# A change to a kernel

A Trainium2 kernel in Tile. Each change is traced through the code before it is run; then its result is given, and at the end why.

## The kernel

This version passes the check below.

~~~python
from contextlib import ExitStack
import concourse.bass as bass
import concourse.tile as tile
from concourse import mybir
from concourse.masks import make_identity
from concourse._compat import with_exitstack
F32 = mybir.dt.float32
AF = mybir.ActivationFunctionType
ALU = mybir.AluOpType
AX = mybir.AxisListType
P = 128
EPS = 1e-5
@with_exitstack
def tile_transformer_block(ctx: ExitStack, tc: tile.TileContext, a: dict, out: bass.AP):
    nc = tc.nc
    x, cond = a["x"], a["ctx_768"]
    w = {k[len("L0_xattn_"):]: v for k, v in a.items() if k.startswith("L0_xattn_")}
    B, S, D = x.shape
    T, DC = cond.shape[1:]
    DA = w["sa_wq"].shape[1]
    DF = w["ff_w2"].shape[0]
    DH = 64
    NPAIR = DA // (2 * DH)
    HP = NPAIR // 2
    NT = S // P
    GT = 4
    NG = NT // GT
    NC = D // P
    HR = P // 2
    NH = D // HR
    CC = DC // 2
    KP = T // 2
    KB = 32
    NB = -(-T // KB)
    VC = 2 * P
    HB = 512
    QG = 2 * KB
    TP = NB * KB
    NM = P // QG
    QH = S // 2
    GH = QH // QG
    NK = HB // KB
    TG = HB // T
    NF = DF // P
    SH = GH // 2
    TF = 2
    LAG = SH // 2
    scale = DH ** -0.5
    const = ctx.enter_context(tc.tile_pool(name="const", bufs=1))
    one = ctx.enter_context(tc.tile_pool(name="one", bufs=1))
    wpool = ctx.enter_context(tc.tile_pool(name="w", bufs=1))
    p2 = ctx.enter_context(tc.tile_pool(name="p2", bufs=2))
    small = ctx.enter_context(tc.tile_pool(name="small", bufs=4))
    pt_ = ctx.enter_context(tc.tile_pool(name="pt", bufs=2))
    pp_ = ctx.enter_context(tc.tile_pool(name="pp", bufs=6))
    ps_s = ctx.enter_context(tc.tile_pool(name="ps_s", bufs=2, space=bass.MemoryType.PSUM))
    ps_m = ctx.enter_context(tc.tile_pool(name="ps_m", bufs=2, space=bass.MemoryType.PSUM))
    ps_o = ctx.enter_context(tc.tile_pool(name="ps_o", bufs=2, space=bass.MemoryType.PSUM))
    def mm_tile(name):
        return ps_m.tile([P, HB], F32, tag="mm", name=name)
    def sum_tile(name):
        return ps_o.tile([P, HB], F32, tag="po", name=name)
    xt = {
        (b, g): const.tile([P, GT, D], F32, tag=f"x{b}{g}", name=f"x{b}{g}")
        for b in range(B) for g in range(NG)
    }
    def load_x(queue, b, t):
        queue.dma_start(
            out=xt[b, t // GT][:, t % GT:t % GT + 2, :],
            in_=x[b, t * P:(t + 2) * P, :].rearrange("(t p) d -> p t d", p=P),
        )
    names = ["ln1_g", "ln1_b", "ln2_g", "ln2_b", "ln3_g", "ln3_b", "ff_b1"]
    twice = names[:4]
    n_of = {n: w[n].shape[0] // (HR if n in twice else P) for n in names}
    n_rows = sum(n_of.values())
    cols = const.tile([P, n_rows], F32, tag="cols", name="cols")
    row_of, r = {}, 0
    for n in names:
        k = n_of[n]
        row_of[n] = r
        if n.startswith("ln1"):
            n_cols = r + k
        r += k
    rows = pp_.tile([n_rows - n_cols, P], F32, tag="P", name="rows")
    for t in range(0, NT // 2, 2):
        load_x(nc.sync, 0, t)
        load_x(nc.scalar, 0, NT // 2 + t)
    for n in names[:2]:
        for r0 in range(0, P, HR):
            (nc.scalar if n == names[0] else nc.sync).dma_start(
                out=cols[r0:r0 + HR, row_of[n]:row_of[n] + NH],
                in_=w[n].rearrange("(r p) -> p r", p=HR),
            )
    bias = {}
    def load_bias(n):
        bias[n] = one.tile([P, D], F32, tag="bias", name=n)
        nc.sync.dma_start(out=bias[n], in_=w[n].partition_broadcast(P))
    def load_rows(pool, tag, name, src, p, queue=nc.sync):
        c = src.shape[0] // p
        t = pool.tile([p, c, src.shape[1]], F32, tag=tag, name=name)
        queue.dma_start(out=t, in_=src.rearrange("(c p) f -> p c f", p=p))
        return t
    def load_slice(name, c0, n, p):
        own = w[name][:, c0:c0 + n]
        if p != HR:
            return load_rows(wpool, name[3:], f"{name}_{c0}", own, p)
        t = wpool.tile(
            [P, NH, n], F32, tag=name[3:], name=f"{name}_{c0}", bufs=2 if name[3:] == "wq" else 1)
        for r0 in range(0, P, HR):
            nc.sync.dma_start(out=t[r0:r0 + HR], in_=own.rearrange("(c p) f -> p c f", p=HR))
        return t
    wsl, wo = {}, {}
    def load_weights(kind, pr, what):
        if kind == "sa" or what == "q" or what == "k":
            wsl[kind, pr, what] = load_slice(
                f"{kind}_w{what}", pr * P, P, HR if kind == "sa" or what == "q" else CC)
        elif pr % 2 == 0:
            wsl[kind, pr, what] = load_slice(f"{kind}_w{what}", pr * P, VC, CC)
    def load_out(kind):
        wo[kind] = load_rows(const, "wo", kind + "_wo", w[kind + "_wo"], P)
    def load_ahead_parts():
        wo["sa"] = const.tile([P, NPAIR, D], F32, tag="wo", name="sa_wo")
        def tile_of_x(t):
            nc.sync.dma_start(
                out=xt[B - 1, t // GT][:, t % GT, :], in_=x[B - 1, t * P:(t + 1) * P, :])
        def chunk(i):
            nc.sync.dma_start(out=wo["sa"][:, i, :], in_=w["sa_wo"][i * P:(i + 1) * P, :])
        return ([lambda t=t: tile_of_x(t) for t in tile_order("sa")],
                [lambda i=i: chunk(i) for i in range(NPAIR)])
    for what in "qkv":
        load_weights("sa", 0, what)
    for n in names[2:]:
        own = rows[row_of[n] - n_cols:row_of[n] - n_cols + n_of[n], :]
        p = HR if n in twice else P
        for f in range(0, P, p):
            nc.sync.dma_start(out=own[:, f:f + p], in_=w[n].rearrange("(r p) -> r p", p=p))
    cn = []
    for b in range(B):
        cn.append(pp_.tile([KP, 2, DC], F32, tag="P", name=f"cn{b}"))
        nc.sync.dma_start(out=cn[b], in_=cond[b].rearrange("(t p) d -> p t d", p=KP))
    load_bias("sa_bo")
    power = const.tile([P, 2], F32, tag="power", name="power")
    nc.gpsimd.memset(power, -0.5)
    ident = const.tile([P, P], F32, tag="ident", name="ident")
    make_identity(nc, ident)
    ctxT = const.tile([CC, 2, B * TP], F32, tag="ctxT", name="ctxT")
    nc.gpsimd.memset(ctxT, 0.0)
    def turn_rows():
        pt = spare["bank"]("p_rows")
        nc.tensor.transpose(
            pt[:, :n_rows - n_cols], rows, ident[:n_rows - n_cols, :n_rows - n_cols]
        )
        return lambda: nc.scalar.copy(cols[:, n_cols:], pt[:, :n_rows - n_cols])
    def turn_context(b):
        pc = spare["bank"](f"pc{b}")
        for c in range(2):
            for i in range(2):
                nc.tensor.transpose(
                    pc[:CC, c * T + i * KP:c * T + (i + 1) * KP],
                    cn[b][:, i, c * CC:(c + 1) * CC], ident[:KP, :KP],
                )
        return lambda: nc.scalar.copy(
            ctxT[:, :, b * TP:b * TP + T], pc[:CC, :2 * T].rearrange("p (c k) -> p c k", c=2)
        )
    hT, vs, qk, oT = {}, {}, {}, {}
    spare = {"bank": mm_tile, "out": mm_tile}
    added = set()
    def norm_pieces(kind, b, first=False):
        ln = {"sa": "ln1", "ca": "ln2", "ff": "ln3"}[kind]
        g0, b0 = row_of[ln + "_g"], row_of[ln + "_b"]
        st = {}
        nh = NC if kind == "ff" else NH
        order = tile_order(kind)
        def stats(t):
            if t == 0:
                st["hT"] = hT[kind, b] = p2.tile(
                    [P, nh, NC * S // nh], F32, tag="hT", name=f"hT_{ln}_{b}")
            if t % 2 == 0:
                st["mv", t] = small.tile([P, 2, 2], F32, tag="mv", name=f"mv_{ln}_{b}_{t}")
            s6 = small.tile([P, 6], F32, tag="st", name=f"st_{ln}_{b}_{t}")
            nc.vector.bn_stats(s6, xt[b, order[t] // GT][:, order[t] % GT, :])
            nc.vector.bn_aggr(st["mv", t // 2 * 2][:, t % 2, :], s6)
        def deviation(t):
            mv = st["mv", t]
            var = small.tile([P, 2], F32, tag="var", name=f"var_{ln}_{b}_{t}")
            (nc.vector if first else nc.gpsimd).tensor_scalar(
                var, mv[:, :, 1], EPS, 1.0, op0=ALU.add, op1=ALU.mult
            )
            rstd = small.tile([P, 2], F32, tag="rstd", name=f"rstd_{ln}_{b}_{t}")
            nc.gpsimd.tensor_tensor(rstd, var, power, ALU.pow)
            st["rstd", t] = rstd
        def normalize(t):
            rstd = st["rstd", t]
            off = small.tile([P, 2], F32, tag="off", name=f"off_{ln}_{b}_{t}")
            nc.vector.scalar_tensor_tensor(
                off, st["mv", t][:, :, 0], -1.0, rstd, op0=ALU.mult, op1=ALU.mult
            )
            pool, tag = (one, "xn") if narrow(kind, b) and not first else (pp_, "P")
            xn = pool.tile([P, nh, 2, D // nh], F32, tag=tag, name=f"xn_{ln}_{b}_{t}")
            st["xn", t] = xn
            for i in range(2):
                xs = xt[b, order[t + i] // GT][:, order[t + i] % GT, :]
                xs, own = xs.rearrange("p (c d) -> p c d", c=nh), xn[:, :, i, :]
                if kind == "ca" and not narrow(kind, b) or first and i == 1:
                    nc.gpsimd.tensor_scalar(
                        own, xs, rstd[:, i:i + 1], off[:, i:i + 1], op0=ALU.mult, op1=ALU.add)
                else:
                    nc.scalar.activation(
                        own, xs, AF.Identity, bias=off[:, i:i + 1], scale=rstd[:, i:i + 1])
        def turn(t):
            n = 2 if first else 1
            bank = mm_tile if first and t == 2 else spare["bank"]
            ph = [bank(f"ph_{ln}_{b}_{t}_{i}") for i in range(n)]
            for i in range(2 * D // P):
                nc.tensor.transpose(
                    ph[i * n * P // (2 * D)][:, i % (2 * D // P // n) * P:][:, :P],
                    st["xn", t].rearrange("p c i d -> p (c i d)")[:, i * P:(i + 1) * P], ident)
            def store():
                k = NC * 2 * P // nh
                for c in range(nh):
                    own = st["hT"][:, c, t // 2 * k:(t // 2 + 1) * k]
                    turned = ph[c * n // nh][:, c % (nh // n) * k:][:, :k]
                    gain, shift = cols[:, g0 + c:g0 + c + 1], cols[:, b0 + c:b0 + c + 1]
                    if first and c < nh // 2:
                        nc.vector.tensor_scalar(
                            own, turned, gain, shift, op0=ALU.mult, op1=ALU.add
                        )
                    else:
                        nc.scalar.activation(own, turned, AF.Identity, bias=shift, scale=gain)
            return store
        return (
            [lambda t=t: stats(t) for t in range(NT)],
            *([lambda t=t, f=f: f(t) for t in range(0, NT, 2)] for f in (deviation, normalize, turn)),
        )
    def tile_order(kind):
        if kind == "ff":
            return list(range(NT))
        return [t for i in range(NT // 2) for t in (i, NT // 2 + i)]
    def narrow(kind, b):
        return kind == "sa" or kind == "ca" and b < B - 1
    def add_biases(kind, b):
        bo = {"sa": "sa_bo", "ca": "ca_bo", "ff": "ff_b2"}[kind]
        def add(t):
            xs = xt[b, t // GT][:, t % GT, :]
            nc.gpsimd.tensor_tensor(xs, xs, bias[bo], ALU.add)
        later.extend(lambda t=t: add(t) for t in range(NT))
        if b == B - 1 and kind != "ff":
            later.append(lambda: load_bias({"sa": "ca_bo", "ca": "ff_b2"}[kind]))
    def norm_beside(kind, b):
        after = {"sa": None, "ca": "sa", "ff": "ca"}[kind]
        stats, deviation, normalize, turn = norm_pieces(kind, b)
        n = 1 if narrow(kind, b) else 2
        lag = {}
        for fns, first in ((turn, 3), (stats, 0), (deviation, 1), (normalize, 2)):
            for i, fn in enumerate(fns):
                t = i if fns is stats else 2 * i + 1
                lag.setdefault(first + t // n, []).append((fn, fns is turn))
        for k in range(NT // n + 3):
            tiles = tile_order(kind)[k * n:(k + 1) * n]
            needs = [(after, b, half, t) for half in range(2) for t in tiles if after]
            def step(fns=lag[k]):
                done = [fn() for fn, _ in fns]
                return next((fn for fn in done if fn), None)
            side.append((any(turns for _, turns in lag[k]), needs, step))
        if not narrow(kind, b):
            side.append((False, (), lambda: add_biases(kind, b)))
    def two_banks(name):
        return [mm_tile(f"{name}_{r}") for r in range(2)]
    def project_both(pq, wt, h, m, t0=0, n=S // 2, at=0):
        for c in range(NH):
            for f in range(0, P, m):
                for r in range(2):
                    own = slice(r * HR, (r + 1) * HR)
                    nc.tensor.matmul(
                        pq[r][f:f + m, at:at + n], lhsT=wt[own, c, f:f + m],
                        rhs=h[own, c, t0:t0 + n], start=(c == 0), stop=(c == NH - 1),
                        tile_position=(r * HR, f),
                    )
    def take_both(dst, pq, mul=None, t0=0, n=S // 2, shared=False):
        for r in range(2):
            k0, own = r * S // 2 + t0, pq[r][:, :n]
            if mul is not None:
                if shared and r:
                    nc.vector.tensor_scalar(
                        dst[:, k0:k0 + n], own, mul, 1.0, op0=ALU.mult, op1=ALU.mult)
                else:
                    nc.scalar.activation(dst[:, k0:k0 + n], own, AF.Copy, scale=mul)
                continue
            dk = dst.rearrange("p (h n j) -> p n h j", h=2, j=KB)[:, k0 // QG:(k0 + n) // QG]
            own = own.rearrange("p (n h j) -> p n h j", h=2, j=KB)
            if shared and r:
                nc.vector.tensor_copy(dk, own)
            else:
                nc.scalar.copy(dk, own)
    def project_self_values(v, pv, wt, h, i0, n):
        for i in range(i0, i0 + n):
            for c in range(NH):
                for r in range(2):
                    own = slice(r * HR, (r + 1) * HR)
                    nc.tensor.matmul(
                        pv[r][:, i * P:(i + 1) * P], lhsT=h[own, c, i * P:(i + 1) * P],
                        rhs=wt[own, c, :], start=(c == 0), stop=(c == NH - 1),
                        tile_position=(r * HR, 0),
                    )
        def store():
            tiles = [slice(r * GT + i0, r * GT + i0 + n) for r in range(2)]
            for r in range(2):
                nc.scalar.copy(
                    v[:, tiles[r], 0, :],
                    pv[r][:, i0 * P:(i0 + n) * P].rearrange("p (t d) -> p t d", d=P))
            if i0 + n == GT:
                nc.sync.dma_start(out=v[:QG, :, 1, :], in_=v[QG:, :, 0, :])
                nc.sync.dma_start(out=v[QG:, :, 1, :], in_=v[:QG, :, 0, :])
        return store
    def costing(n, fn):
        fn.banks = n
        return fn
    def self_unit(b, pr):
        qk["sa", b, pr] = (
            p2.tile([P, S], F32, tag="QT", name=f"q_sa{b}_{pr}"),
            p2.tile([P, S], F32, tag="KT", name=f"k_sa{b}_{pr}"),
            pt_.tile([P, NT, 2, P], F32, tag="V", name=f"v_sa{b}_{pr}"),
        )
    def self_queries(b, pr, m=KB, t0=0):
        pq = two_banks(f"pq_sa{b}_{pr}")
        project_both(pq, wsl["sa", pr, "q"], hT["sa", b], m, t0, S // 2 - t0)
        return lambda: take_both(qk["sa", b, pr][0], pq, scale, t0, S // 2 - t0)
    def self_pieces(b, pr, parts=1):
        def q():
            self_unit(b, pr)
            return self_queries(b, pr)
        def k():
            pk = two_banks(f"pk_sa{b}_{pr}")
            project_both(pk, wsl["sa", pr, "k"], hT["sa", b], KB)
            return lambda: take_both(qk["sa", b, pr][1], pk)
        return [costing(2, q), costing(2, k)] + value_pieces(b, pr, parts)
    def value_pieces(b, pr, parts):
        n = GT // parts
        return [
            costing(2, lambda i=i: project_self_values(
                qk["sa", b, pr][2], two_banks(f"pv_sa{b}_{pr}_{i}"), wsl["sa", pr, "v"],
                hT["sa", b], i * n, n))
            for i in range(parts)
        ]
    def out_piece(kind, b, half, t):
        o = oT[kind, b, half]
        py = spare["out"](f"py_{kind}{b}_{half}_{t}")
        for i in range(HP):
            nc.tensor.matmul(
                py[:, :D], lhsT=o[:, i, t * P:(t + 1) * P], rhs=wo[kind][:, half * HP + i, :],
                start=(i == 0), stop=(i == HP - 1),
            )
        xs = xt[b, t // GT][:, t % GT, :]
        def add():
            nc.vector.tensor_tensor(xs, py[:, :D], xs, ALU.add)
            added.add((kind, b, half, t))
        add.adds = True
        return add
    def scores(u, q, k, g):
        sc = ps_s.tile([P, 2, HB], F32, tag="s", name=f"s_{u}")
        for a4 in range(4):
            a2, h = divmod(a4, 2)
            for j in range(2):
                r = slice(j * DH, (j + 1) * DH)
                c = g * QG + a2 * KB
                nc.tensor.matmul(
                    sc[a4 * KB:(a4 + 1) * KB, j, :], lhsT=q[r, c:c + KB],
                    rhs=k[r, h * HB:(h + 1) * HB], start=True, stop=True,
                    tile_position=(j * DH, a4 * KB),
                )
        return sc
    def exponents(u, sc, st, i):
        pr = pp_.tile([P, 2, HB], F32, tag="P", name=f"p_{u}")
        for j in range(2):
            nc.scalar.activation(
                pr[:, j, :], sc[:, j, :], AF.Exp, bias=st[:, 0, 0, i, j:j + 1],
                accum_out=st[:, 0, 1, i, j:j + 1],
            )
        return pr
    def exchange(st):
        for a4 in range(4):
            o4 = a4 ^ 1
            nc.sync.dma_start(
                out=st[a4 * KB:(a4 + 1) * KB, 1], in_=st[o4 * KB:(o4 + 1) * KB, 0]
            )
    def join(u, st):
        dd = small.tile([P, 2, 4], F32, tag="dd", name=f"dd_{u}")
        neg = st[:, :, 0].rearrange("p s i j -> p s (i j)")
        nc.gpsimd.tensor_tensor(dd[:, 0, :], neg[:, 1, :], neg[:, 0, :], ALU.subtract)
        nc.gpsimd.tensor_tensor(dd[:, 1, :], neg[:, 0, :], neg[:, 1, :], ALU.subtract)
        nc.gpsimd.tensor_scalar(dd, dd, 0.0, 1.0, op0=ALU.min, op1=ALU.mult)
        ee = small.tile([P, 2, 4], F32, tag="ee", name=f"ee_{u}")
        nc.scalar.activation(ee, dd, AF.Exp)
        zz = small.tile([P, 2, 4], F32, tag="zz", name=f"zz_{u}")
        nc.gpsimd.tensor_tensor(zz, ee, st[:, :, 1].rearrange("p s i j -> p s (i j)"), ALU.mult)
        den = small.tile([P, 4], F32, tag="den", name=f"den_{u}")
        nc.gpsimd.tensor_tensor(den, zz[:, 0, :], zz[:, 1, :], ALU.add)
        return ee, den
    def weigh(po, v, pT, t):
        for e in range(2):
            for a2 in range(2):
                r = slice(a2 * QG, (a2 + 1) * QG)
                n = 2 * t + (e ^ a2)
                for j in range(2):
                    nc.tensor.matmul(
                        po[a2][j * DH:(j + 1) * DH, :QH // 2],
                        lhsT=v[r, t, e, j * DH:(j + 1) * DH], rhs=pT[r, j * NK + n, :],
                        start=(t == 0 and e == 0), stop=(t == NT - 1 and e == 1),
                        tile_position=(a2 * QG, j * DH),
                    )
    work, outs = [], []
    side, lates = [], []
    drain = []
    stores, adds = [], []
    later = []
    def run(piece):
        done = piece()
        if done is not None:
            (adds if getattr(done, "adds", False) else stores).append(done)
    def flush(queue):
        for fn in queue:
            fn()
        queue.clear()
    def run_work(n, n_side, bank=None, n_sum=0):
        while n > 0 and work:
            n -= work[0].banks
            run(work.pop(0))
        for _ in range(min(n_side, len(side))):
            needs_bank, needs, fn = side[0]
            if needs_bank and not bank and n <= 0 or not added.issuperset(needs):
                break
            if needs_bank and not bank:
                n -= 1
            spare["bank"] = bank or mm_tile
            run(fn)
            side.pop(0)
        for i in range(min(max(n, 0) + n_sum, len(outs))):
            spare["out"] = mm_tile if i < n else sum_tile
            run(outs.pop(0))
    def out_pieces(kind, b, half, tiles):
        outs.extend(lambda t=t: out_piece(kind, b, half, t) for t in tiles)
    units = [(b, pr) for b in range(B) for pr in range(NPAIR)]
    NU = len(units)
    SA = 2 * SH * NU
    joins, groups, halves = [], [], {}
    def scale_groups(u, st, members):
        ee, den = join(u, st)
        def reciprocals():
            rd = small.tile([P, 4], F32, tag="rd", name=f"rd_{u}")
            nc.vector.reciprocal(rd, den)
            for i, pr in enumerate(members):
                for j in range(2):
                    c = 2 * i + j
                    nc.gpsimd.tensor_scalar(
                        pr[:, j, :], pr[:, j, :], rd[:, c:c + 1], ee[:, 0, c:c + 1],
                        op0=ALU.mult, op1=ALU.mult,
                    )
                groups.append(pr)
        return reciprocals
    def turn_groups(p):
        h, g = divmod(p, SH)
        if g == 0:
            halves[h] = pt_.tile([P, 2 * NK, QH // 2], F32, tag="pT", name=f"pT_{h}")
        for i in range(2):
            c = (2 * g + i) * KB
            nc.vector.transpose(
                halves[h][:, :, c:c + KB], groups.pop(0).rearrange("p j (n k) -> p (j n) k", k=KB)
            )
    def self_values(h, part):
        b, pr = units[h // 2]
        if part == 0:
            halves[h, "po"] = [sum_tile(f"po_{h}_{a2}") for a2 in range(2)]
            if pr % HP == 0 and h % 2 == 0:
                oT["sa", b, pr // HP] = pt_.tile([P, HP, S], F32, tag="oT", name=f"o_sa{b}_{pr}")
        po = halves[h, "po"]
        for t in range(NT // 2 * part, NT // 2 * (part + 1)):
            weigh(po, qk["sa", b, pr][2], halves[h], t)
        if part == 0:
            return None
        dst = oT["sa", b, pr // HP][:, pr % HP, (h % 2) * QH:(h % 2 + 1) * QH]
        def store():
            for a2 in range(2):
                nc.scalar.copy(
                    dst.rearrange("p (g a i) -> p g a i", a=2, i=KB)[:, :, a2, :],
                    po[a2][:, :QH // 2].rearrange("p (g i) -> p g i", i=KB),
                )
        return store
    def self_first(p):
        b, pr = units[p // (2 * SH)]
        g = p % (2 * SH)
        q, k, _ = qk["sa", b, pr]
        st = small.tile([P, 2, 2, 2, 2], F32, tag="st8", name=f"st_{p}")
        sc = [scores(f"{p}_{i}", q, k, 2 * g + i) for i in range(2)]
        for i in range(2):
            nc.vector.tensor_reduce(st[:, 0, 0, i, :], sc[i], AX.X, ALU.max, negate=True)
        def then():
            members = [exponents(f"{p}_{i}", sc[i], st, i) for i in range(2)]
            late = scale_groups(*joins.pop(0)) if joins else None
            exchange(st)
            joins.append((p, st, members))
            return late
        return then
    held = []
    def self_beside(ui):
        parts = 2 if 0 < ui < HP else 1
        nxt = self_pieces(*units[ui + 1], parts) if ui + 1 < NU else cross_pieces(*units[0])
        if ui + 1 < NU:
            work.extend(nxt)
        else:
            work.extend(nxt[:1])
            held.extend(nxt[1:])
        if ui >= HP:
            ob, oh = divmod((ui - HP) // HP, 2)
            t0 = (ui % HP) * 2
            out_pieces("sa", ob, oh, tile_order("ca")[t0:t0 + 2])
        if ui == 1:
            norm_beside("sa", 1)
        if ui in (HP, HP + 2):
            add_biases("sa", (ui - HP) // 2)
        if ui == NPAIR + 1:
            norm_beside("ca", 0)
    def load_ahead(p):
        ui, n = divmod(p, 2 * SH)
        for what in "qkv":
            at = {"q": 2, "k": 3, "v": 2 * SH - 1}[what] + 3 * (ui == 0 and what != "v")
            if n != at:
                continue
            if ui + 2 < NU:
                load_weights("sa", units[ui + 2][1], what)
            elif ui + 2 == NU or what == "q":
                load_weights("ca", units[ui + 2 - NU][1], what)
        if p >= SA - 2:
            load_weights("ca", units[1][1] if p == SA - 2 else units[2][1], "kq"[p - SA + 2])
    CG = [(t, min(TG, NT - t)) for t in range(0, NT, TG)]
    CA = len(CG) * NU
    crossed, pTc = {}, {}
    def cross_queries(b, pr, m=P, t0=0, n=S // 2):
        if t0 == 0:
            qk["ca", b, pr] = (
                p2.tile([P, S], F32, tag="QT", name=f"q_ca{b}_{pr}"),
                p2.tile([P, S], F32, tag="KT", name=f"k_ca{b}_{pr}"),
            )
        pq = two_banks(f"pq_ca{b}_{pr}_{t0}")
        project_both(pq, wsl["ca", pr, "q"], hT["ca", b], m, t0, n)
        return lambda: take_both(qk["ca", b, pr][0], pq, scale, t0, n)
    def cross_keys(b, pr, bank=mm_tile):
        pk = bank(f"pk_ca{b}_{pr}")
        for c in range(2):
            nc.tensor.matmul(
                pk[:, :T], lhsT=wsl["ca", pr, "k"][:, c, :],
                rhs=ctxT[:, c, b * TP:b * TP + T], start=(c == 0), stop=(c == 1),
            )
        return lambda: nc.scalar.copy(qk["ca", b, pr][1][:, :T], pk[:, :T])
    def context_values(b, pr):
        v = vs["ca", b, pr // 2] = pt_.tile([P, NM + 2, VC], F32, tag="V", name=f"v_ca{b}_{pr}")
        nc.vector.memset(v[:, NM:, :], 0.0)
        pv = mm_tile(f"pv_ca{b}_{pr}")
        for n, k0 in enumerate((0, TP - P)):
            for c in range(2):
                nc.tensor.matmul(
                    pv[:, n * VC:(n + 1) * VC], lhsT=ctxT[:, c, b * TP + k0:b * TP + k0 + P],
                    rhs=wsl["ca", pr, "v"][:, c, :], start=(c == 0), stop=(c == 1),
                )
        last = P // KB - 1
        def store():
            for n in range(NM):
                own = slice(n * QG, (n + 1) * QG)
                nc.scalar.copy(v[own, n, :], pv[own, :VC])
            nc.scalar.copy(v[last * KB:, NM + last % 2, :], pv[last * KB:, VC:])
            later.insert(0, lambda: [
                nc.sync.dma_start(
                    out=v[(1 - n) * QG:(2 - n) * QG, n, :], in_=v[n * QG:(n + 1) * QG, n, :])
                for n in range(NM)
            ])
            later.insert(1, lambda: [
                nc.sync.dma_start(
                    out=v[a4 * KB:(a4 + 1) * KB, NM + a4 % 2, :],
                    in_=v[last * KB:, NM + last % 2, :])
                for a4 in range(last)
            ])
        return store
    def cross_pieces(b, pr):
        return [costing(2, lambda: cross_queries(b, pr, KB)), costing(1, lambda: cross_keys(b, pr)),
                costing(1, lambda: context_values(b, pr))]
    def cross_first(c):
        ui, n = divmod(c, len(CG))
        b, pr = units[ui]
        t0, nt = CG[n]
        q, k = qk["ca", b, pr]
        k = k[:, :T]
        sc = ps_s.tile([P, 2, HB], F32, tag="s", name=f"sc_{c}")
        for i in range(nt):
            for j in range(2):
                r = slice(j * DH, (j + 1) * DH)
                nc.tensor.matmul(
                    sc[:, j, i * T:(i + 1) * T], lhsT=q[r, (t0 + i) * P:(t0 + i + 1) * P],
                    rhs=k[r, :], start=True, stop=True,
                )
        neg = small.tile([P, 2, 4], F32, tag="zz", name=f"neg_{c}")
        nc.vector.tensor_reduce(
            neg[:, :, :nt], sc[:, :, :nt * T].rearrange("p j (i k) -> p j i k", k=T), AX.X, ALU.max,
            negate=True,
        )
        def then():
            pr_ = pp_.tile([P, 2, TG, NB * KB], F32, tag="P", name=f"p_{c}")
            nc.gpsimd.memset(pr_[:, :, :, T:], 0.0)
            den = small.tile([P, 2, TG], F32, tag="den", name=f"den_{c}")
            for j in range(2):
                for i in range(nt):
                    nc.scalar.activation(
                        pr_[:, j, i, :T], sc[:, j, i * T:(i + 1) * T], AF.Exp,
                        bias=neg[:, j, i:i + 1], accum_out=den[:, j, i:i + 1],
                    )
            def late():
                rden = small.tile([P, 2, TG], F32, tag="rden", name=f"rden_{c}")
                nc.vector.reciprocal(rden[:, :, :nt], den[:, :, :nt])
                for j in range(2):
                    for i in range(nt):
                        nc.gpsimd.tensor_scalar(
                            pr_[:, j, i, :T], pr_[:, j, i, :T], rden[:, j, i:i + 1], 1.0,
                            op0=ALU.mult, op1=ALU.mult,
                        )
                crossed[c] = pr_
            return late
        return then
    def cross_turn(c):
        ui, n = divmod(c, len(CG))
        t0, nt = CG[n]
        pr_ = crossed.pop(c)
        for j in range(2):
            nc.vector.transpose(
                pTc["ring"][:, ui % 3, :, j, t0 * KB:(t0 + nt) * KB].rearrange(
                    "p n (i q) -> p i n q", q=KB),
                pr_[:, j, :nt, :].rearrange("p i (n k) -> p i n k", k=KB),
            )
    def cross_regroup(c):
        ui, n = divmod(c - len(CG) - 2, len(CG))
        if n != 0 or not 0 <= ui < NU:
            return
        for a2 in range(2):
            for a4 in range(P // KB):
                half, e = divmod(a4, 2)
                own = slice(a4 * KB, (a4 + 1) * KB)
                src = slice((2 * half + a2) * KB, (2 * half + a2 + 1) * KB)
                blocks = pTc["ring"][src, ui % 3, :2 * NM].rearrange("p (m e) j q -> p m e (j q)", e=2)
                nc.sync.dma_start(
                    out=pTc["pairs"][own, a2].rearrange("p m j q -> p m (j q)"), in_=blocks[:, :, e])
    def cross_values(ui, a2):
        b, pr = units[ui]
        v, v0 = vs["ca", b, pr // 2], pr % 2 * P
        if a2 == 0 and pr % HP == 0:
            oT["ca", b, pr // HP] = pt_.tile([P, HP, S], F32, tag="oT", name=f"o_ca{b}_{pr}")
        quarters = (a2, 2 + a2)
        po = {a4: (mm_tile if a2 else sum_tile)(f"poc_{ui}_{a4}") for a4 in quarters}
        for m in range(NM + 1):
            for a4 in quarters:
                r0 = a4 // 2 * QG
                r = slice(r0, r0 + QG)
                for j in range(2):
                    nc.tensor.matmul(
                        po[a4][j * DH:(j + 1) * DH, :NT * KB],
                        lhsT=v[r, m + a2 * (m == NM), v0 + j * DH:v0 + (j + 1) * DH],
                        rhs=pTc["pairs"][r, a2, m, j] if m < NM else
                        pTc["ring"][r, ui % 3, NB - 1, j, :],
                        start=(m == 0), stop=(m == NM),
                        tile_position=(r0, j * DH),
                    )
        dst = oT["ca", b, pr // HP][:, pr % HP, :].rearrange(
            "p (t a q) -> p t a q", a=P // KB, q=KB)
        def store():
            for a4 in quarters:
                nc.vector.tensor_copy(
                    dst[:, :, a4, :], po[a4][:, :NT * KB].rearrange("p (t q) -> p t q", q=KB)
                )
        return store
    def cross_beside(ui):
        if ui + 1 < NU:
            for what in "kv" if ui else "":
                load_weights("ca", units[ui + 1][1], what)
        if ui == 2:
            norm_beside("ca", B - 1)
        if ui > HP + 1:
            ob, oh = divmod((ui - HP - 2) // HP, 2)
            t0 = ((ui - HP - 2) % HP) * 2
            out_pieces("ca", ob, oh, (t0, t0 + 1))
        if ui == NU - 3:
            norm_beside("ff", 0)
    def cross_drain(c):
        n = c - 2
        if 0 <= n < CA:
            cross_turn(n)
    def cross_weigh(c):
        ui, n = divmod(c - 2 * len(CG) - 2, len(CG))
        if n == 0 and 0 <= ui < NU:
            for part in range(2):
                run(lambda: cross_values(ui, part))
            flush(stores)
    NBL = NT // TF
    FF = B * NBL * NF
    gated, sums = [], {}
    def hold_gated():
        wf = pt_.tile([P, 2 * NK, QH // 2], F32, tag="pT", name="wf").rearrange("p a b -> p (a b)")
        n1, n2 = NC * 2 * DF, NF * D
        w1 = wf[:, :n1].rearrange("p (c f) -> p c f", c=NC)
        w2 = wf[:, n1:n1 + n2].rearrange("p (f d) -> p f d", f=NF)
        pTc["pairs"] = wf[:, n1 + n2:n1 + n2 + 2 * NM * 2 * NT * KB].rearrange(
            "p (a m j q) -> p a m j q", a=2, m=NM, j=2)
        def part1(c, f):
            nc.sync.dma_start(out=w1[:, c, f:f + HB], in_=w["ff_w1"][c * P:(c + 1) * P, f:f + HB])
        def part2(f):
            nc.sync.dma_start(
                out=w2[:, f:f + 2, :],
                in_=w["ff_w2"][f * P:(f + 2) * P, :].rearrange("(f p) d -> p f d", p=P),
            )
        parts = [lambda c=c, f=f: part1(c, f) for c in range(NC) for f in range(0, 2 * DF, HB)]
        parts.extend(lambda f=f: part2(f) for f in range(0, NF, 2))
        return w1, w2, parts
    def gate_slot(k):
        blk, f = divmod(k, NF)
        b, t0 = divmod(blk * TF, NT)
        b1 = row_of["ff_b1"]
        h = hT["ff", b]
        if f == 0:
            sums[blk, "u"] = pt_.tile([P, NF, TF * P], F32, tag="V", name=f"u{blk}")
        pa = ps_s.tile([P, 2, HB], F32, tag="s", name=f"pa{k}")
        for half in (1, 0):
            for c in range(NC):
                nc.tensor.matmul(
                    pa[:, half, :TF * P],
                    lhsT=w1[:, c, half * DF + f * P:half * DF + (f + 1) * P],
                    rhs=h[:, c, t0 * P:(t0 + TF) * P], start=(c == 0), stop=(c == NC - 1),
                )
        gate = pp_.tile([P, TF * P], F32, tag="P", name=f"gate{k}")
        nc.scalar.activation(
            gate, pa[:, 1, :TF * P], AF.Gelu, bias=cols[:, b1 + NF + f:b1 + NF + f + 1]
        )
        nc.vector.scalar_tensor_tensor(
            sums[blk, "u"][:, f, :], pa[:, 0, :TF * P], cols[:, b1 + f:b1 + f + 1], gate,
            op0=ALU.add, op1=ALU.mult,
        )
        gated.append(k)
    def sum_slot():
        k = gated.pop(0)
        blk, f = divmod(k, NF)
        b, t0 = divmod(blk * TF, NT)
        if f == 0:
            sums[blk] = [sum_tile(f"pf{blk}_{i}") for i in range(TF)]
        for i in range(TF):
            nc.tensor.matmul(
                sums[blk][i][:, :D], lhsT=sums[blk, "u"][:, f, i * P:(i + 1) * P], rhs=w2[:, f, :],
                start=(f == 0), stop=(f == NF - 1),
            )
        if f < NF - 1:
            return None
        def store():
            n = TF if blk < B * NBL - 1 else 1
            for i in range(0, TF, n):
                for t in range(t0 + i, t0 + i + n):
                    xs = xt[b, t // GT][:, t % GT, :]
                    nc.vector.tensor_tensor(xs, sums[blk][t - t0][:, :D], xs, ALU.add)
                t = t0 + i
                (nc.scalar if i else nc.sync).dma_start(
                    out=out[b, t * P:(t + n) * P, :].rearrange("(t p) d -> p t d", p=P),
                    in_=xt[b, t // GT][:, t % GT:t % GT + n, :],
                )
        return store
    with tc.manual_schedule():
        stats, deviation, normalize, turn = norm_pieces("sa", 0, True)
        spare["bank"] = sum_tile
        def emit(*pieces):
            for piece in pieces:
                run(piece)
            flush(stores)
        self_unit(*units[0])
        own = [ps_s.tile([P, 2, HB], F32, tag="s", name=f"first_{r}") for r in range(2)]
        banks = {"q": [own[r][:, 0, :] for r in range(2)], "k": [own[r][:, 1, :] for r in range(2)]}
        def part(what, i):
            at = banks[what] if i < 2 else banks["k2"]
            project_both(at, wsl["sa", 0, what], hT["sa", 0], P, i * P, P, i % 2 * P)
        def take(what, i):
            at = banks[what] if i < 2 else banks["k2"]
            take_both(qk["sa", 0, 0]["qk".index(what)], at, scale if what == "q" else None,
                      i * P, 2 * P, shared=True)
        for _ in range(27):
            nc.tensor.transpose(own[0][:, 1, :P], ident, ident)
        emit(stats[0], stats[1], deviation[0])
        emit(stats[2], stats[3], normalize[0], deviation[1], stats[4], normalize[1])
        copies = [turn[0](), turn[1]()]
        copies[0]()
        part("q", 0)
        part("k", 0)
        emit(stats[5], deviation[2])
        copies[1]()
        emit(stats[6], normalize[2], stats[7], deviation[3])
        copies = turn[2]()
        part("q", 1)
        emit(normalize[3])
        copies()
        part("k", 1)
        copies = turn[3]()
        banks["k2"] = two_banks("first_k")
        part("k", 2)
        copies()
        take("q", 0)
        take("k", 0)
        part("k", 3)
        take("k", 2)
        tiles, chunks = load_ahead_parts()
        later.append(lambda: load_weights("sa", units[1][1], "k"))
        later.append(lambda: load_weights("sa", units[1][1], "q"))
        later.extend(tiles + chunks)
        side.append((True, (), turn_rows))
        side.extend((True, (), lambda b=b: turn_context(b)) for b in range(B))
        work.append(costing(2, lambda: self_queries(*units[0], P, 2 * P)))
        work.extend(value_pieces(*units[0], 2))
        for p in range(SA):
            if p % (2 * SH) == 0:
                self_beside(p // (2 * SH))
            if p == SA - SH:
                work.extend(held)
                held.clear()
            if p == LAG + 1:
                load_weights("sa", units[1][1], "v")
            then = self_first(p)
            flush(stores)
            late = then()
            if p >= LAG:
                turn_groups(p - LAG)
            flush(adds)
            if late:
                late()
            if later and (p < 2 * SH * HP or p % (2 * SH) in (2, 4, 6)):
                later.pop(0)()
            load_ahead(p)
            h, hg = divmod(p, SH)
            if h == 0 or hg < LAG:
                run_work(2 if p < SA - SH else 1, h % 2 or h == 0, sum_tile)
            else:
                run(lambda: self_values(h - 1, hg - LAG))
        for c in range(CA):
            if c == 0:
                pTc["ring"] = pt_.tile(
                    [P, 2 * NK, QH // 2], F32, tag="pT", name="pT_ca"
                ).rearrange("p a b -> p (a b)")[:, :3 * 2 * NB * NT * KB].rearrange(
                    "p (u n j q) -> p u n j q", u=3, n=NB, j=2)
            if c == SH + 1:
                out_pieces("sa", B - 1, 1, tile_order("ca"))
                outs.append(lambda: load_out("ca"))
            if c == SH + 1:
                w1, w2, parts = hold_gated()
                add_biases("ca", 0)
                others = later[:] + [lambda: None] * (len(parts) - len(later))
                later[:] = [fn for pair in zip(parts, others) for fn in pair] + others[len(parts):]
            if c % len(CG) == 0:
                cross_beside(c // len(CG))
            elif c % len(CG) == 1 and len(CG) < c < CA - 2 * len(CG):
                load_weights("ca", units[c // len(CG) + 2][1], "q")
            ui, n = divmod(c, len(CG))
            nxt = units[ui + 1] if ui + 1 < NU else None
            flush(adds)
            then = cross_first(c)
            flush(stores)
            if c == 1:
                turn_groups(SA - 2)
            elif c == LAG + 1:
                turn_groups(SA - 1)
            flush(drain)
            flush(lates)
            lates.append(then())
            if c == 1:
                drain.append(scale_groups(*joins.pop(0)))
            cross_drain(c)
            if ui == 0:
                if n == 1:
                    run(lambda: cross_queries(*nxt))
                    run(lambda: cross_keys(*nxt, sum_tile))
            elif n < len(CG) - 1:
                if nxt:
                    run(lambda: cross_queries(*nxt, t0=n * S // 4, n=S // 4))
                if c <= SH:
                    run(lambda: self_values(2 * NU - 1, n))
                elif len(outs) > 2:
                    run_work(0, 1, None, 2)
                else:
                    run_work(0, 1, sum_tile)
            else:
                cross_weigh(c)
                if nxt:
                    run(lambda: cross_keys(*nxt, sum_tile))
                    flush(stores)
                run_work(0, 1, None, 1)
                spare["out"] = mm_tile
                if outs:
                    run(outs.pop(0))
                if nxt and nxt[1] % 2 == 0:
                    run(lambda: context_values(*nxt))
            cross_regroup(c)
            for _ in range(min(2, len(later))):
                later.pop(0)()
        for k in range(FF):
            c = CA + k
            flush(adds)
            gate_slot(k)
            flush(stores)
            flush(lates)
            if k == 3 * len(CG):
                norm_beside("ff", B - 1)
            cross_drain(c)
            cross_weigh(c)
            cross_regroup(c)
            if k == 0:
                out_pieces("ca", B - 1, 0, range(NT - 2 * TF, NT))
            if k == len(CG) + 2:
                out_pieces("ca", B - 1, 1, range(NT))
            if k > len(CG) + 2:
                for _ in range(min(2, len(gated) - 1)):
                    run(sum_slot)
                flush(stores)
            run_work(2, 1)
            if later:
                later.pop(0)()
        while gated:
            run(sum_slot)
            flush(stores)
_INS = [
    "x", "ctx_768",
    "L0_xattn_ln1_g", "L0_xattn_ln1_b", "L0_xattn_ln2_g", "L0_xattn_ln2_b",
    "L0_xattn_ln3_g", "L0_xattn_ln3_b",
    "L0_xattn_sa_wq", "L0_xattn_sa_wk", "L0_xattn_sa_wv", "L0_xattn_sa_wo", "L0_xattn_sa_bo",
    "L0_xattn_ca_wq", "L0_xattn_ca_wk", "L0_xattn_ca_wv", "L0_xattn_ca_wo", "L0_xattn_ca_bo",
    "L0_xattn_ff_w1", "L0_xattn_ff_b1", "L0_xattn_ff_w2", "L0_xattn_ff_b2",
]
def kernel(**inputs):
    import numpy as _np
    import concourse.bacc as _bacc
    from concourse.bass_utils import run_bass_kernel_spmd as _run
    nc = _bacc.Bacc("TRN2", target_bir_lowering=False, num_devices=1)
    arrays, args = {}, {}
    for name in _INS:
        v = _np.ascontiguousarray(inputs[name])
        arrays[f"in_{name}_dram"] = v
        args[name] = nc.dram_tensor(
            f"in_{name}_dram", v.shape, mybir.dt.from_np(v.dtype), kind="ExternalInput"
        ).ap()
    shape = arrays["in_x_dram"].shape
    out = nc.dram_tensor("out_0_dram", shape, F32, kind="ExternalOutput").ap()
    with tile.TileContext(nc) as tc:
        tile_transformer_block(tc, args, out)
    r = _run(nc, [arrays], core_ids=[0])
    return r.results[0]["out_0_dram"]
~~~

## The check

Each version is built for the chip and then run in the instruction-level simulator with its race detector on. The run must end, and the outputs must be finite and agree with the reference within bounds. A version can fail by a data race, a semaphore race, a deadlock, NaN or inf, wrong values, a read of memory that it has not written, or a refusal by the build. The simulator fills memory that was never written with NaN and refuses most reads of bytes that still belong to an earlier tile. Tile gives a tile its slot at its first write; tiles of one tag take their slots in the order in which the code first writes them, while other ready work may be reordered; a deadlock over slots is found when the kernel is built.

## Change 1, to the kernel above

~~~diff
--- before.py
+++ after.py
@@ -469,7 +469,8 @@
     def self_values(h, part):
         b, pr = units[h // 2]
         if part == 0:
-            halves[h, "po"] = [sum_tile(f"po_{h}_{a2}") for a2 in range(2)]
+            bank = sum_tile if h < 2 * NU - 1 else mm_tile
+            halves[h, "po"] = [bank(f"po_{h}_{a2}") for a2 in range(2)]
             if pr % HP == 0 and h % 2 == 0:
                 oT["sa", b, pr // HP] = pt_.tile([P, HP, S], F32, tag="oT", name=f"o_sa{b}_{pr}")
         po = halves[h, "po"]
@@ -534,23 +535,20 @@
     CG = [(t, min(TG, NT - t)) for t in range(0, NT, TG)]
     CA = len(CG) * NU
     crossed, pTc = {}, {}
-    def cross_queries(b, pr, m=P, t0=0, n=S // 2):
-        if t0 == 0:
-            qk["ca", b, pr] = (
-                p2.tile([P, S], F32, tag="QT", name=f"q_ca{b}_{pr}"),
-                p2.tile([P, S], F32, tag="KT", name=f"k_ca{b}_{pr}"),
-            )
-        pq = two_banks(f"pq_ca{b}_{pr}_{t0}")
-        project_both(pq, wsl["ca", pr, "q"], hT["ca", b], m, t0, n)
-        return lambda: take_both(qk["ca", b, pr][0], pq, scale, t0, n)
+    def cross_queries(b, pr, m=P, bank=mm_tile):
+        q = qk["ca", b, pr, "q"] = p2.tile([P, S], F32, tag="QT", name=f"q_ca{b}_{pr}")
+        pq = [bank(f"pq_ca{b}_{pr}_{r}") for r in range(2)]
+        project_both(pq, wsl["ca", pr, "q"], hT["ca", b], m)
+        return lambda: take_both(q, pq, scale)
     def cross_keys(b, pr, bank=mm_tile):
+        k = qk["ca", b, pr, "k"] = p2.tile([P, S], F32, tag="KT", name=f"k_ca{b}_{pr}")
         pk = bank(f"pk_ca{b}_{pr}")
         for c in range(2):
             nc.tensor.matmul(
                 pk[:, :T], lhsT=wsl["ca", pr, "k"][:, c, :],
                 rhs=ctxT[:, c, b * TP:b * TP + T], start=(c == 0), stop=(c == 1),
             )
-        return lambda: nc.scalar.copy(qk["ca", b, pr][1][:, :T], pk[:, :T])
+        return lambda: nc.scalar.copy(k[:, :T], pk[:, :T])
     def context_values(b, pr):
         v = vs["ca", b, pr // 2] = pt_.tile([P, NM + 2, VC], F32, tag="V", name=f"v_ca{b}_{pr}")
         nc.vector.memset(v[:, NM:, :], 0.0)
@@ -586,8 +584,7 @@
         ui, n = divmod(c, len(CG))
         b, pr = units[ui]
         t0, nt = CG[n]
-        q, k = qk["ca", b, pr]
-        k = k[:, :T]
+        q, k = qk["ca", b, pr, "q"], qk["ca", b, pr, "k"][:, :T]
         sc = ps_s.tile([P, 2, HB], F32, tag="s", name=f"sc_{c}")
         for i in range(nt):
             for j in range(2):
@@ -674,23 +671,20 @@
                 )
         return store
     def cross_beside(ui):
-        if ui + 1 < NU:
-            for what in "kv" if ui else "":
-                load_weights("ca", units[ui + 1][1], what)
         if ui == 2:
             norm_beside("ca", B - 1)
         if ui > HP + 1:
             ob, oh = divmod((ui - HP - 2) // HP, 2)
             t0 = ((ui - HP - 2) % HP) * 2
             out_pieces("ca", ob, oh, (t0, t0 + 1))
-        if ui == NU - 3:
+        if ui == NU - 4:
             norm_beside("ff", 0)
     def cross_drain(c):
         n = c - 2
         if 0 <= n < CA:
             cross_turn(n)
     def cross_weigh(c):
-        ui, n = divmod(c - 2 * len(CG) - 2, len(CG))
+        ui, n = divmod(c - 2 * len(CG) - 1, len(CG))
         if n == 0 and 0 <= ui < NU:
             for part in range(2):
                 run(lambda: cross_values(ui, part))
@@ -808,7 +802,7 @@
         tiles, chunks = load_ahead_parts()
         later.append(lambda: load_weights("sa", units[1][1], "k"))
         later.append(lambda: load_weights("sa", units[1][1], "q"))
-        later.extend(tiles + chunks)
+        later.extend([lambda: None] + tiles + chunks)
         side.append((True, (), turn_rows))
         side.extend((True, (), lambda b=b: turn_context(b)) for b in range(B))
         work.append(costing(2, lambda: self_queries(*units[0], P, 2 * P)))
@@ -819,8 +813,6 @@
             if p == SA - SH:
                 work.extend(held)
                 held.clear()
-            if p == LAG + 1:
-                load_weights("sa", units[1][1], "v")
             then = self_first(p)
             flush(stores)
             late = then()
@@ -835,6 +827,8 @@
             h, hg = divmod(p, SH)
             if h == 0 or hg < LAG:
                 run_work(2 if p < SA - SH else 1, h % 2 or h == 0, sum_tile)
+                if p == LAG:
+                    load_weights("sa", units[1][1], "v")
             else:
                 run(lambda: self_values(h - 1, hg - LAG))
         for c in range(CA):
@@ -851,49 +845,60 @@
                 add_biases("ca", 0)
                 others = later[:] + [lambda: None] * (len(parts) - len(later))
                 later[:] = [fn for pair in zip(parts, others) for fn in pair] + others[len(parts):]
-            if c % len(CG) == 0:
-                cross_beside(c // len(CG))
-            elif c % len(CG) == 1 and len(CG) < c < CA - 2 * len(CG):
-                load_weights("ca", units[c // len(CG) + 2][1], "q")
             ui, n = divmod(c, len(CG))
             nxt = units[ui + 1] if ui + 1 < NU else None
+            if n == 0:
+                cross_beside(ui)
+            elif n == 1 and 1 <= ui < NU - 2:
+                load_weights("ca", units[ui + 2][1], "q")
+            elif n == 2:
+                for i, what in ((2, "k"), (1, "v")):
+                    if 1 < ui + i < NU:
+                        load_weights("ca", units[ui + i][1], what)
+            if c == 0:
+                run(lambda: cross_keys(*nxt))
             flush(adds)
             then = cross_first(c)
             flush(stores)
             if c == 1:
                 turn_groups(SA - 2)
-            elif c == LAG + 1:
-                turn_groups(SA - 1)
+            if n == 1 and ui > 1 and nxt:
+                run(lambda: cross_keys(*nxt, sum_tile))
+                flush(stores)
             flush(drain)
             flush(lates)
             lates.append(then())
+            if c == 0:
+                drain.append(scale_groups(*joins.pop(0)))
+            if c == 2:
+                turn_groups(SA - 1)
+            cross_drain(c)
             if c == 1:
-                drain.append(scale_groups(*joins.pop(0)))
-            cross_drain(c)
-            if ui == 0:
-                if n == 1:
+                run(lambda: cross_queries(*nxt))
+            elif c == 2:
+                run(lambda: cross_queries(*units[2], bank=sum_tile))
+            elif c == 3:
+                run(lambda: self_values(2 * NU - 1, 0))
+            elif c == 4:
+                run(lambda: self_values(2 * NU - 1, 1))
+                run(lambda: cross_keys(*nxt, sum_tile))
+            elif n == 0 and ui:
+                if nxt:
                     run(lambda: cross_queries(*nxt))
-                    run(lambda: cross_keys(*nxt, sum_tile))
-            elif n < len(CG) - 1:
-                if nxt:
-                    run(lambda: cross_queries(*nxt, t0=n * S // 4, n=S // 4))
-                if c <= SH:
-                    run(lambda: self_values(2 * NU - 1, n))
-                elif len(outs) > 2:
-                    run_work(0, 1, None, 2)
-                else:
-                    run_work(0, 1, sum_tile)
-            else:
+                run_work(0, 1)
+            elif n == 1:
+                run_work(0, 1, sum_tile)
+                if ui % 2 == 0:
+                    run(lambda: context_values(*units[ui]))
+                run_work(0, 0, n_sum=1)
+                run_work(1, 0)
+                flush(adds)
+                flush(stores)
                 cross_weigh(c)
-                if nxt:
-                    run(lambda: cross_keys(*nxt, sum_tile))
-                    flush(stores)
-                run_work(0, 1, None, 1)
-                spare["out"] = mm_tile
-                if outs:
-                    run(outs.pop(0))
-                if nxt and nxt[1] % 2 == 0:
-                    run(lambda: context_values(*nxt))
+            elif n == 2:
+                run_work(0, 1, sum_tile)
+                if len(outs) > 2:
+                    run_work(2, 0)
             cross_regroup(c)
             for _ in range(min(2, len(later))):
                 later.pop(0)()
@@ -903,16 +908,16 @@
             gate_slot(k)
             flush(stores)
             flush(lates)
-            if k == 3 * len(CG):
+            if k == 3 * len(CG) - 1:
                 norm_beside("ff", B - 1)
             cross_drain(c)
             cross_weigh(c)
             cross_regroup(c)
             if k == 0:
                 out_pieces("ca", B - 1, 0, range(NT - 2 * TF, NT))
-            if k == len(CG) + 2:
+            if k == len(CG) + 1:
                 out_pieces("ca", B - 1, 1, range(NT))
-            if k > len(CG) + 2:
+            if k > len(CG) + 1:
                 for _ in range(min(2, len(gated) - 1)):
                     run(sum_slot)
                 flush(stores)
~~~

### Trace

1. Diff by hunk.
 - `self_values`: the last half (h=31) takes its two `po` banks from tag "mm" instead of "po".
 - `cross_queries`/`cross_keys`: QT and KT are allocated separately, under keys `(...,"q")` and `(...,"k")`. Queries cover all 512 columns in one go, with a selectable bank.
 - `cross_first`: reads the new keys.
 - `cross_beside`: the k/v loads leave; the ff norm of batch 0 starts at NU-4.
 - `cross_weigh`: offset 8 becomes 7.
 - Self phase: one no-op enters `later`; the v load of unit 1 moves from the top of p=3 to the end of p=2.
 - Cross loop: loads, keys, queries, values and side work are re-placed; joins and `turn_groups` come one slot earlier.
 - FF loop: three thresholds drop by one.

2. Sizes. S=1024 (S/2 fits HB), so NT=8, SH=4, LAG=2. `blocks` plus the tail block give NB=5, so TG=3 and CG has 3 entries. Two tiles per unit over HP units must cover 8, so HP=4, NPAIR=8, NU=16. SA=128, CA=48. `turn` puts 2·D columns in one bank, consistent with D=256. `NF` is taken as 8, since w1+w2+pairs = 4096+2048+2048 = 8192 floats exactly fill the pT tile.

3. Self start. Does the v load at p=2 overwrite "wv" (one buffer) too early? `run_work` runs queries at p=0, value part 0 at p=1, part 1 at p=2; the load follows in code. Unit 1 values run at p=5. The no-op shifts x tiles of batch 1 to p=3..10; the side step that reads them first comes at p=12. `wo` chunks end at p=18, read from unit 4 on. Closed.

4. Last self groups. After p=127, `joins` holds 127 and `groups` holds 126's pair. c=0 runs `scale_groups` and queues `reciprocals`. c=1 runs `turn_groups(126)`, then flushes `drain`, which appends 127's pair. c=2 runs `turn_groups(127)` with two groups present. Tag P, 6 slots: c2 takes 126a (turned at c=1), c4 takes 127a (turned at c=2). No slot is wanted before its last read.

5. Tag pT, 2 slots. The ring's first write is `cross_turn(0)` at c=2, in the slot of pT_30, last read at p=127. `wf` is first written at c=5 in the slot of pT_31, whose last read is `self_values(31,1)` at c=4. Order holds.

6. PSUM at c=0..5. c=0: keys of unit 1 in mm, stored by the flush at c=0. c=1: queries 1 in both mm, stored at c=2. c=2: queries 2 in both sum banks; po_30 was stored at c=0; these are stored at c=3. c=3,4: po_31 holds both mm banks; does anything else ask for mm between? At c=4 `cross_keys(*nxt, sum_tile)` uses sum, and no `run_work` runs. po_31 is stored at c=5 before `run_work(2, 0)` asks for mm. No cycle.

7. QT and KT, 2 slots each. q_ca1 takes q_sa15 (last read p=127). q_ca2 takes q_ca0: its last read is `cross_first(2)`, ahead of the c=2 queries. For u≥3, queries run at 3(u-1) and store one slot later; unit u-2 was last read at 3u-4. k_ca1 at c=0, k_ca2 at c=4 (k_ca0 last read c=2), k_u at 3u-2 afterwards. Is every operand written before `cross_first(3u)`? q_ca1 at c=2, k_ca1 at c=0, q_ca2 at c=3, k_ca2 at the c=5 flush; later ones at 3u-2. Yes. No other reader uses the old three-part ca key.

8. Weights. k of unit 1 is loaded at p=126, unit 2 at c=2, unit ui+2 at 3ui+2; used at c=0, c=4 and 3(ui+1)+1. q: units 1 and 2 at p=122 and p=127, unit 3 at c=4 in the slot of unit 1 (used c=1). v: unit 2 at c=5, used at c=7; unit 8 at c=23, used at c=25. Each single-buffer load follows the previous use.

9. V tag. `context_values(2)` at c=7 takes v_sa15, last read c=4. The pair (u,u+1) is written at 3u+1, last read at 3u+10, and its slot is wanted at 3u+13. u0 at c=48 needs v_ca12, last read c=46; u1 at k=8 needs v_ca14, last read k=4. The store of v inserts its DMAs at the front of `later`, issued the same slot, before unit 2's values at c=13. v_ca0's DMAs come at p=126 and c=0, values at c=7.

10. The earlier weigh. Unit ui: turns at 3ui+2..3ui+4, regroup at 3ui+5, values at 3ui+7, next regroup at 3ui+8. `pairs` is neither stale nor overwritten; the ring third is rewritten at 3ui+11. Suspicion: cross_values needs all four banks at n==1. Before it `flush(adds)` and `flush(stores)` run; pending until then are at most ph+py in sum and pv+py in mm. That closes it.

11. outs, side and oT. Eight sa pieces queue at c=5: two run at c=5, two at c=7, two at c=8, two at c=10; `load_out("ca")` runs at c=13, after the last sa read of `wo`. The ca norm of batch 1 has steps at c=6,8,9,11,13,14,16 and biases at c=17; its hT is needed at c=21. oT ca(0,1) is first written at c=19, after the sa outs ended at c=10. ca(0,0) outs run at c=19,22,25,28, before c=31. ca(0,1) outs run at c=31,34,37,40, before c=43. Each ca group queues after its last values: c=18 after c=16, c=30 after c=28, c=42 after c=40, k=4 after that slot's weigh.

12. ff norm of batch 0, queued at c=36: steps at c=36,37,38,41,43,44,46, biases queued at c=47. hT is ready before gate 0. `ff_b2` was loaded near c=23. The biases of tiles 0,1 are added at c=47, the rest by k=5; block 0 is stored at k=8. xn from c=38 is turned at c=41 with three P tiles in between, below six.

13. FF. The last cross values are at k=4; `sums` takes both sum banks from k=5. `run_work(2,1)` uses mm only. The ca(1,1) outs run at k=4..7 and are flushed at k=8, where the batch 1 norm starts; it ends by k=15 and gate 32 reads it. u2 at k=16 follows the sums of block 0 at k=8.

14. Weighing. No slot order, bank, key or value order is broken. The riskiest new access is po_31 in both mm banks across c=3 and c=4; the c=5 `flush(stores)` before `run_work(2, 0)` closes it. The next is the weigh one slot earlier, closed by regroup at 3ui+5. The forecast is a pass.

Verdict before the run: it passes the check (chance of passing: 90 in 100).

### Result

The version passed the check. It also gave the right result on a Trainium2 chip.

## Why change 1 passed

A near version deadlocked:

~~~text
DeadlockException: Deadlock detected!
Tile v_ca0_4_11687 (needed by I-11688, InstMemset from kernel.py::554) is waiting for a slot of tag 'V' of pool 'pt' (bufs=2); all of that tag's slots are held by v_ca0_0_10898, v_ca0_2_11336.
Tile poc_1_2_11710 (needed by I-11713, InstMatmult from kernel.py::657) is waiting for a slot of tag 'po' of pool 'ps_o' (bufs=2); all of that tag's slots are held by poc_1_0_11709, py_sa1_1_3_11694.
If the tiles on a line above must be live at the same time, raise bufs= for their tag or give some of them another tag.
  line 952, in kernel: with tile.TileContext(nc) as tc:
~~~

From that version to this one:

~~~diff
--- before.py
+++ after.py
@@ -550,8 +550,8 @@
             )
         return lambda: nc.scalar.copy(k[:, :T], pk[:, :T])
-    def context_values(b, pr, bank=mm_tile):
+    def context_values(b, pr):
         v = vs["ca", b, pr // 2] = pt_.tile([P, NM + 2, VC], F32, tag="V", name=f"v_ca{b}_{pr}")
         nc.vector.memset(v[:, NM:, :], 0.0)
-        pv = bank(f"pv_ca{b}_{pr}")
+        pv = mm_tile(f"pv_ca{b}_{pr}")
         for n, k0 in enumerate((0, TP - P)):
             for c in range(2):
@@ -852,7 +852,8 @@
             elif n == 1 and 1 <= ui < NU - 2:
                 load_weights("ca", units[ui + 2][1], "q")
-            elif n == 2 and ui < NU - 2:
-                for what in "kv":
-                    load_weights("ca", units[ui + 2][1], what)
+            elif n == 2:
+                for i, what in ((2, "k"), (1, "v")):
+                    if 1 < ui + i < NU:
+                        load_weights("ca", units[ui + i][1], what)
             if c == 0:
                 run(lambda: cross_keys(*nxt))
@@ -882,5 +883,4 @@
                 run(lambda: self_values(2 * NU - 1, 1))
                 run(lambda: cross_keys(*nxt, sum_tile))
-                run(lambda: context_values(*nxt, sum_tile))
             elif n == 0 and ui:
                 if nxt:
@@ -889,6 +889,6 @@
             elif n == 1:
                 run_work(0, 1, sum_tile)
-                if nxt and nxt[1] % 2 == 0:
-                    run(lambda: context_values(*nxt))
+                if ui % 2 == 0:
+                    run(lambda: context_values(*units[ui]))
                 run_work(0, 0, n_sum=1)
                 run_work(1, 0)
~~~

The easiest place to break is tag "V", with two slots. `v_ca0_0` serves units 0 and 1, and its last read is `cross_values(1)`. `cross_weigh` runs that when c-7=3, at c=10.

In the near version, `if nxt and nxt[1] % 2 == 0` ran `context_values` of unit 4 at c=10, before `cross_weigh(c)` in the same slot. `v_ca0_2` had been made at c=4. The memset of `v_ca0_4` therefore needed the slot whose last reader came later in code, as the message says: held by `v_ca0_0`, `v_ca0_2`.

The second line likely follows. `py_sa1_1_3` is the sum-bank piece of c=10. Its add is a Vector instruction behind the Vector memset in the order that `tc.manual_schedule()` keeps, so its bank never frees for `poc_1_2`.

Here `if ui % 2 == 0: run(lambda: context_values(*units[ui]))` writes unit u at 3u+1. Pair (u,u+1) is last read at 3u+10 and its slot is wanted at 3u+13, one unit later. `v_ca0_2` comes at c=7 and `v_ca0_4` at c=13, past c=10. Unit 2's own values come at c=13, so the later write is still early enough.

The rule comes from the code and the message: the release of a slot must not depend, directly or through a queue or a bank, on the write that waits for it.

The trace in hindsight. The forecast was right. Step 9 decides it: written at 3u+1, last read at 3u+10, slot wanted at 3u+13. Step 11's outs schedule agrees with the message, where `py_sa1_1_3` holds a sum bank at c=10. The final step ranks po_31 in both mm banks as riskiest. That is closed too, but the near version shows tag "V" as the tight place. Step 1 overstates one move: `turn_groups(SA - 2)` stays at c=1, and only `turn_groups(SA - 1)` comes a slot earlier, at c=2, as step 4 has it. Step 2 inferred shapes that are not printed, and took NF as 8 because w1, w2 and pairs then fill 8192 floats. The pass settles the open slot and bank orders of steps 4 to 13; the chip run separately gave the right result.

To carry over. When a software pipeline's allocation or its last reader moves by a slot, write both as formulas in the unit number and check, within one slot too, that the last read stands in code before the first write that reuses the buffer, or at least does not wait behind that write.
